# Masked dense attention followed by a graph attention adapter on 384 nodes

A Trainium2 kernel in raw Bass, and a series of changes to it. Each change is traced through the code, then its result is given.

The sync queue streams 61 weight chunks through three `w_raw` slots, and the scalar and vector queues split each into a high and a low part in a ring of four. The tensor queue forms each `product` from three matmuls in PSUM, for the projections, 16-head masked softmax attention, a down projection, four-head graph attention over 51 edge tiles and an up projection. The gpsimd queue scatters edge weights, edge counts and edge scores into DRAM tables with indirect DMAs and adds `bo` to the input rows in `xn`, which the vector queue later uses in `residual`. Many SBUF views lie on one 138 KiB arena and are reused over time. All order between queues, and between DMAs and the reuse of their bytes, comes from explicit semaphore waits.

## The inputs

The reference program's inputs, by name, type and shape:

~~~text
x: float32 [384, 1024]
src: int32 [6528]
dst: int32 [6528]
edge_type_5: int32 [6528]
L0_gnn_edge_type_weights: float32 [4]
L0_gnn_wq: float32 [1024, 1024]
L0_gnn_bq: float32 [1024]
L0_gnn_wk: float32 [1024, 1024]
L0_gnn_bk: float32 [1024]
L0_gnn_wv: float32 [1024, 1024]
L0_gnn_bv: float32 [1024]
L0_gnn_wiq: float32 [1024, 1024]
L0_gnn_biq: float32 [1024]
L0_gnn_wik: float32 [1024, 1024]
L0_gnn_bik: float32 [1024]
L0_gnn_wiv: float32 [1024, 1024]
L0_gnn_biv: float32 [1024]
L0_gnn_wo: float32 [1024, 1024]
L0_gnn_bo: float32 [1024]
L1_gnn_rms_w: float32 [1024]
L1_gnn_W_down: float32 [1024, 256]
L1_gnn_Wl: float32 [256, 256]
L1_gnn_Wr: float32 [256, 256]
L1_gnn_att: float32 [4, 64]
L1_gnn_W_up: float32 [256, 1024]
~~~

## The kernel

This version passes the check below. Parts that the changes do not touch are left out, as marked.

~~~python
from contextlib import ExitStack
import numpy as np
import concourse.bass as bass
from concourse import mybir
F32 = mybir.dt.float32
F32R = mybir.dt.float32r
I32 = mybir.dt.int32
U32 = mybir.dt.uint32
BF16 = mybir.dt.bfloat16
ALU = mybir.AluOpType
ACT = mybir.ActivationFunctionType
AX = mybir.AxisListType
P = 128
N = 384
NT = N // P
F = 1024
FT = F // P
H0, D0 = 16, 64
SCALE0 = 1.0 / 8.0
H1, D1 = 4, 64
HID = H1 * D1
HG = HID + H1
E = 6528
ET = E // P
GT = 3
EG = ET // GT
MASK_TILES = 30
MASK_LAG = 10
NN = N * N
FAR = -2.0e37
SLOPE = 0.2
EPS_LN = 1e-5
EPS_RMS = 1e-6
EPS_DEN = 1e-16
V0, V2_, K0, K2_, Q0, Q2_, O0, DOWN, LR, UP, CHUNKS = 0, 8, 16, 24, 32, 40, 48, 56, 58, 59, 61
XP = 4
RAW = 3
RING = 4
AHEAD = 3
FT_ORDER = [6, 7, 0, 1, 2, 3, 4, 5]
BQ, BK, BV, BIQ, BIK, RMSW = range(6)
def evac_number(g):
    if g < V2_:
        return g
    if g < O0:
        return g - 8
    return 40 + g - DOWN
def gnn(nc, w_stream, xT, x, cols, biv, bo, etw, att, edges, srcL, dstL, out):
    ctx = ExitStack()
    with ctx:
        def sb(name, shape, dt):
            return ctx.enter_context(nc.sbuf_tensor(name, shape, dt))
        def sem(name):
            return ctx.enter_context(nc.semaphore(name))
        psum = ctx.enter_context(nc.psum_tensor("psum", [P, 8, 512], F32))
        bank = [psum[:, i, :] for i in range(8)]
        tab_mask = [nc.dram_tensor(f"tab_mask{i}", [NN + P, 1], F32, kind="Internal").ap() for i in range(2)]
        tab_count = nc.dram_tensor("tab_count", [NN + P, 1], F32, kind="Internal").ap()
        tab_score = [nc.dram_tensor(f"tab_score{i}", [NN + P, H1], F32, kind="Internal").ap() for i in range(2)]
        w_raw = sb("w_raw", [P, RAW, F], F32)
        w_hi = sb("w_hi", [P, RING, F], F32R)
        w_lo = sb("w_lo", [P, RING, F], F32R)
        xn = sb("xn", [P, NT, F], F32)
        colv = sb("colv", [P, 6, FT], F32)
        ident = sb("ident", [P, P], F32)
        ident_r = sb("ident_r", [P, P], F32R)
        later_mask = sb("later_mask", [P, P], BF16)
        node_id = sb("node_id", [P, NT], F32)
        dump_row = sb("dump_row", [P, 1], F32)
        self_idx = sb("self_idx", [P, NT], I32)
        w4 = sb("w4", [P, 4], F32)
        sp = sb("sp", [P, 4, 4], F32)
        ints = sb("ints", [P, 3, ET], I32)
        srcf = sb("srcf", [P, ET], F32)
        dstf = sb("dstf", [P, ET], F32)
        typf = sb("typf", [P, ET], F32)
        key0 = sb("key0", [P, ET], F32)
        key1 = sb("key1", [P, ET], F32)
        wedge = sb("wedge", [P, ET], F32)
        wtmp = sb("wtmp", [P, ET], F32)
        same = sb("same", [P, ET], F32)
        later = sb("later", [P, ET], F32)
        keep = sb("keep", [P, ET], F32)
        gap = sb("gap", [P, 2, ET], F32)
        idx0 = sb("idx0", [P, ET], I32)
        idx1 = sb("idx1", [P, ET], I32)
        neg_max = sb("neg_max", [P, H0, NT], F32)
        row_sum = sb("row_sum", [P, H0, NT], F32)
        inv_sum = sb("inv_sum", [P, H0, NT], F32)
# ... lines 90 to 96 left out
        K = 1024
        ARENA = 138 * K
        base = nc.sbuf_base
        ctx.enter_context(nc.sbuf_tensor("arena", [P, ARENA // 4], F32))
        def at(name, offset, shape, dt):
            return nc.alloc_sbuf_tensor_at(name, shape, dt, offset=base + offset)
# ... lines 103 to 112 left out
        q2_hi = at("q2_hi", 96 * K, [P, 2, N], F32R)
        q2_lo = at("q2_lo", 99 * K, [P, 2, N], F32R)
        s_buf = at("s_buf", 102 * K, [P, 2, NT, N], F32)
        pt_hi = at("pt_hi", 111 * K, [P, 2, NT, N], F32R)
        pt_lo = at("pt_lo", 120 * K, [P, 2, NT, N], F32R)
        mask = at("mask", 129 * K, [P, NT, N], F32)
        bias_row = at("bias_row", 134 * K, [P, F], F32)
        eq = at("eq", 96 * K, [P, 2, GT, P], BF16)
        eql = at("eql", 98 * K, [P, GT, P], BF16)
        eq_copy = at("eq_copy", 99 * K, [P, 2, GT, P], BF16)
        xT_raw = at("xT_raw", 102 * K, [P, FT, N], F32)
        diag = at("diag", 114 * K, [P, NT, N], F32)
        init_mask = at("init_mask", 119 * K, [P, NT, N], F32)
        far = at("far", 48 * K, [P, NN * H1 // P], F32)
        mask_more = at("mask_more", 102 * K, [P, NT, N], F32)
        onehot = at("onehot", 0, [P, 2, 2 * NT, GT * P], F32R)
        h_hi = at("h_hi", 18 * K, [P, 2, N], F32R)
        h_lo = at("h_lo", 21 * K, [P, 2, N], F32R)
        o2_hi = at("o2_hi", 0, [P, 2, N], F32R)
        o2_lo = at("o2_lo", 3 * K, [P, 2, N], F32R)
        b_hi = at("b_hi", 24 * K, [P, FT, N], F32R)
        b_lo = at("b_lo", 36 * K, [P, FT, N], F32R)
        src_row = at("src_row", 48 * K, [P, E], I32)
        dst_row = at("dst_row", 48 * K + 4 * E, [P, E], I32)
        lr_hi = at("lr_hi", 102 * K, [P, NT, 2, HG], F32R)
        lr_lo = at("lr_lo", 109 * K, [P, NT, 2, HG], F32R)
        xs = at("xs", 116 * K, [P, NT, F], F32)
        z_buf = at("z_buf", 116 * K, [P, 2, GT, HID], F32)
        za_buf = at("za_buf", 122 * K, [P, 2, GT, HID], F32)
        att_row = at("att_row", 134 * K, [P, HID], F32)
        sc0 = at("sc0", 24 * K, [P, NT, N * H1], F32)
        sc1 = at("sc1", 42 * K, [P, NT, N * H1], F32)
        p1 = at("p1", 60 * K, [P, NT, H1, N], F32)
        at_hi = at("at_hi", 78 * K, [P, 2, NT, N], F32R)
        at_lo = at("at_lo", 87 * K, [P, 2, NT, N], F32R)
        x_loaded = [sem(f"x_loaded{i}") for i in range(XP)]
        xn_loaded = sem("xn_loaded")
        small_loaded = sem("small_loaded")
        biv_loaded = sem("biv_loaded")
        bo_loaded = sem("bo_loaded")
        att_loaded = sem("att_loaded")
        w_loaded = [sem(f"w_loaded{i}") for i in range(RAW)]
        w_hi_ready = sem("w_hi_ready")
        w_lo_ready = sem("w_lo_ready")
        xhi_ready = sem("xhi_ready")
# ... lines 158 to 192 left out
        t_done = sem("t_done")
        pt_hi_ready = sem("pt_hi_ready")
        pt_lo_ready = sem("pt_lo_ready")
        av_done = sem("av_done")
        oT_hi_ready = sem("oT_hi_ready")
        oT_lo_ready = sem("oT_lo_ready")
        out0_done = sem("out0_done")
        out0_part = sem("out0_part")
        var_ready = sem("var_ready")
        std_ready = sem("std_ready")
        xs_ready = sem("xs_ready")
        bt_done = sem("bt_done")
        b_hi_ready = sem("b_hi_ready")
        b_lo_ready = sem("b_lo_ready")
        lr_done = sem("lr_done")
        g_ready = sem("g_ready")
        lr_hi_ready = sem("lr_hi_ready")
        lr_lo_ready = sem("lr_lo_ready")
        rows_loaded = sem("rows_loaded")
        onehot_ready = sem("onehot_ready")
        msg_done = sem("msg_done")
        z_ready = sem("z_ready")
        z_used = sem("z_used")
        score_ready = sem("score_ready")
        score_put = [sem(f"score_put{i}") for i in range(2)]
        scores_loaded = [sem(f"scores_loaded{r}") for r in range(NT)]
        max1_ready = sem("max1_ready")
        exp1_done = sem("exp1_done")
        sum1_ready = sem("sum1_ready")
        p1_ready = sem("p1_ready")
        t1_done = sem("t1_done")
        at_hi_ready = sem("at_hi_ready")
        at_lo_ready = sem("at_lo_ready")
        av1_done = sem("av1_done")
        o2_hi_ready = sem("o2_hi_ready")
        o2_lo_ready = sem("o2_lo_ready")
        up_done = sem("up_done")
        x2_ready = sem("x2_ready")
        stored = sem("stored")
        block = ctx.enter_context(nc.Block())
        def tile_ahead(h):
            return 1 if h == 0 else h // 2 + 1 if h % 2 == 1 and 1 < h < H0 - 1 else None
        def rows(h):
            return slice(64 * (h % 2), 64 * (h % 2) + 64)
        def xT_raw_sum(i):
            return xT_raw[:].rearrange("p k n -> p (k n)")[:, 512 * i:512 * i + 512]
        def wait_used(eng, g):
            if V2_ <= g < K0:
                eng.wait_ge(v2_done, g - V2_ + 1 if g < K0 - 1 else FT + NT - 1)
            elif O0 <= g < O0 + RING:
                eng.wait_ge(out0_part, g - O0 + 1)
            elif O0 + RING <= g < DOWN:
                eng.wait_ge(out0_done, 2 * NT)
            elif g == LR:
                eng.wait_ge(lr_done, NT)
            else:
                eng.wait_ge(proj_done, evac_number(g) + 1)
        @block.sync
        def _(eng):
            def load_chunk(g):
                if g >= RAW:
                    eng.wait_ge(w_hi_ready, g - RAW + 1)
                    eng.wait_ge(w_lo_ready, g - RAW + 1)
                eng.dma_start(w_raw[:, g % RAW, :], w_stream[g]).then_inc(w_loaded[g % RAW], 16)
            for c in range(XP):
                s = slice(2 * c, 2 * c + 2)
                eng.dma_start(xT_raw[:, s, :], xT[:, s, :]).then_inc(x_loaded[c], 16)
                if c == 0:
                    load_chunk(0)
                    eng.dma_start(ints[:], edges).then_inc(small_loaded, 16)
                    eng.dma_start(w4[:], etw.partition_broadcast(P)).then_inc(small_loaded, 16)
                    eng.dma_start(colv[:], cols).then_inc(small_loaded, 16)
            load_chunk(1)
            for g in range(2, CHUNKS):
                if g == V2_ + 1:
                    eng.dma_start(bias_row[:], biv.partition_broadcast(P)).then_inc(biv_loaded, 16)
                if g == V2_ + 2:
                    eng.wait_ge(consts, 3)
                    eng.dma_start(tab_count[0:NN, :].rearrange("(r p m) o -> p r (m o)", p=P, m=N), diag[:]) \
                       .then_inc(count_filled, 16)
                    eng.dma_start(tab_count[NN:NN + P, :], diag[:, 0, 0:1]).then_inc(count_filled, 16)
                if V2_ + 4 <= g < V2_ + 6:
                    eng.wait_ge(far_ready, 1)
                    eng.dma_start(tab_score[g - V2_ - 4][0:NN, :].rearrange("(p m) h -> p (m h)", p=P), far[:]) \
                       .then_inc(score_filled, 16)
                if g == V2_ + 6:
                    eng.dma_start(xn[:], x.rearrange("(r p) f -> p r f", p=P)).then_inc(xn_loaded, 16)
                if g == K0 + 7:
                    eng.wait_ge(v2_sum, 6)
                    eng.dma_start(bias_row[:], bo.partition_broadcast(P)).then_inc(bo_loaded, 16)
                load_chunk(g)
                if g == DOWN + 1:
                    eng.wait_ge(av_done, H0)
                    eng.dma_start(src_row[:], srcL.partition_broadcast(P)).then_inc(rows_loaded, 16)
                    eng.dma_start(dst_row[:], dstL.partition_broadcast(P)).then_inc(rows_loaded, 16)
                    eng.wait_ge(xb_ready, 1)
                    eng.dma_start(att_row[:], att.partition_broadcast(P)).then_inc(att_loaded, 16)
            for i in range(2):
                eng.wait_ge(score_put[i], 16 * ((ET + NT + 1 - i) // 2))
            eng.wait_ge(msg_done, GT * (EG + 1))
            for r in range(NT):
                for sc, tab in zip((sc0, sc1), tab_score):
                    eng.dma_start(sc[:, r, :], tab[r * P * N:(r + 1) * P * N, :].rearrange("(p s) h -> p (s h)", p=P)) \
                       .then_inc(scores_loaded[r], 16)
            for r in range(NT):
                eng.wait_ge(x2_ready, r + 1)
                eng.dma_start(out[r * P:(r + 1) * P, :], xn[:, r, :]).then_inc(stored, 16)
            eng.wait_ge(stored, 16 * NT)
        @block.gpsimd
        def _(eng):
# ... lines 303 to 321 left out
            eng.dma_start(tab_mask[1][0:NN, :].rearrange("(p m) o -> p (m o)", p=P), far[:, 0:NN // P]) \
               .then_inc(tab_filled, 16)
            eng.memset(far[:, NN // P:], FAR).then_inc(far_ready, 1)
            eng.wait_ge(init_ready, 1)
            eng.dma_start(tab_mask[0][0:NN, :].rearrange("(r p m) o -> p r (m o)", p=P, m=N), init_mask[:]) \
               .then_inc(tab_filled, 16)
            eng.wait_ge(tab_filled, 32)
            for step in range(MASK_LAG + ET - MASK_TILES):
                for i, t in enumerate((step, MASK_TILES + step - MASK_LAG)):
                    first, end = (0, MASK_TILES) if i == 0 else (MASK_TILES, ET)
                    if not first <= t < end:
                        continue
                    eng.wait_ge(idx_ready, t // GT + 1)
                    if t > first:
                        eng.wait_ge(mask_put[i], 16 * (t - first))
                    eng.indirect_dma_start(tab_mask[i], bass.IndirectOffsetOnAxis(ap=idx0[:, t:t + 1].bitcast(U32), axis=0),
                                           wedge[:, t:t + 1], None).then_inc(mask_put[i], 16)
            eng.wait_ge(mask_put[0], 16 * MASK_TILES)
            eng.wait_ge(mask_put[1], 16 * (ET - MASK_TILES))
            eng.wait_ge(v2_lo_ready, 6)
            for i, dst in enumerate((mask, mask_more)):
                eng.dma_start(dst[:], tab_mask[i][0:NN, :].rearrange("(r p m) o -> p r (m o)", p=P, m=N)) \
                   .then_inc(mask_loaded, 16)
            eng.wait_ge(xn_loaded, 16)
            eng.wait_ge(bo_loaded, 16)
            for r in range(NT):
                ins = eng.tensor_tensor(xn[:, r, :], xn[:, r, :], bias_row[:], ALU.add)
            ins.then_inc(xb_ready, 1)
            eng.wait_ge(count_filled, 32)
            eng.wait_ge(same_ready, EG)
            for t in range(ET):
                if t >= 1:
                    eng.wait_ge(count_put, 16 * t)
                eng.indirect_dma_start(tab_count, bass.IndirectOffsetOnAxis(ap=idx1[:, t:t + 1].bitcast(U32), axis=0),
                                       same[:, t:t + 1], None, compute_op=ALU.add).then_inc(count_put, 16)
            eng.wait_ge(count_put, 16 * ET)
            eng.dma_start(count[:], tab_count[0:NN, :].rearrange("(r p m) o -> p r (m o)", p=P, m=N)) \
               .then_inc(count_loaded, 16)
            eng.wait_ge(score_filled, 32)
            for t in range(NT + ET):
                if t % GT == 0:
                    eng.wait_ge(score_ready, t // GT + 1)
                if t >= 2:
                    eng.wait_ge(score_put[t % 2], 16 * (t // 2))
                ix = self_idx[:, t:t + 1] if t < NT else idx1[:, t - NT:t - NT + 1]
                eng.indirect_dma_start(tab_score[t % 2], bass.IndirectOffsetOnAxis(ap=ix.bitcast(U32), axis=0),
                                       score_e[:, t, :], None).then_inc(score_put[t % 2], 16)
        @block.scalar
        def _(eng):
            def split(g):
                if g >= CHUNKS:
                    return
                eng.wait_ge(w_loaded[g % RAW], 16 * (g // RAW + 1))
                if g >= RING:
                    wait_used(eng, g - RING)
                eng.activation(w_hi[:, g % RING, :], w_raw[:, g % RAW, :], ACT.Copy).then_inc(w_hi_ready, 1)
            def evac(g, dst, bias):
                n = evac_number(g)
                eng.wait_ge(proj_done, n + 1)
                eng.activation(dst, bank[n % 2][:, 0:N], ACT.Identity, bias=bias).then_inc(evac_hi, 1)
            def count_same(j):
                eng.wait_ge(eq_ready, j + 1)
                if j >= 2:
                    eng.wait_ge(same_ready, j - 1)
                for i in range(GT):
                    t = GT * j + i
                    ins = eng.activation(eq_copy[:, j % 2, i, :], eq[:, j % 2, i, :], ACT.Copy, accum_out=same[:, t:t + 1])
                ins.then_inc(same_ready, 1)
            for c in range(XP):
                s = slice(2 * c, 2 * c + 2)
# ... lines 392 to 402 left out
            for g in range(V0, V2_):
                split(g + AHEAD)
                evac(g, a_hi[:, g - V0, :], colv[:, BV, g - V0:g - V0 + 1])
                if g > V0:
                    count_same(g - V0 - 1)
            for g in range(V2_, K0):
                split(g + AHEAD)
                count_same(g - V0 - 1)
            for i, g in enumerate(range(K0, K2_)):
                split(g + AHEAD)
                if i < 6:
                    eng.wait_ge(v2_sum, i + 1)
                    r, c = divmod(i, 2)
                    eng.activation(v2_hi[:, r, 512 * c:512 * c + 512], xT_raw_sum(i), ACT.Copy).then_inc(v2_hi_ready, 1)
                evac(g, a_hi[:, g - K0, :], colv[:, BK, g - K0:g - K0 + 1])
                if g - V0 - 1 < EG:
                    count_same(g - V0 - 1)
            eng.wait_ge(tab_filled, 32)
            eng.wait_ge(score_filled, 32)
            for g in range(K2_, Q0):
                split(g + AHEAD)
                evac(g, k2_hi[:, g - K2_, :], colv[:, BIK, g - K2_:g - K2_ + 1])
            for g in range(Q0, Q2_):
                split(g + AHEAD)
                evac(g, a_hi[:, g - Q0, :], colv[:, BQ, g - Q0:g - Q0 + 1])
            split(Q2_ + AHEAD)
            evac(Q2_, q2_hi[:, 0, :], colv[:, BIQ, 0:1])
            def out_hi(k):
                eng.wait_ge(av_done, k + 1)
                eng.activation(oT_hi[rows(k), k // 2, :], bank[7][rows(k), 0:N], ACT.Copy).then_inc(oT_hi_ready, 1)
            def prob_hi(k, i):
                c = NT * k + i
                eng.wait_ge(t_done, c + 1)
                eng.activation(pt_hi[:, k % 2, i, :], bank[5 + c % 2][:, 0:N], ACT.Copy).then_inc(pt_hi_ready, 1)
            def exponential(h, r):
                eng.wait_ge(s_ready, NT * h + r + 1)
                eng.activation(s_buf[:, h % 2, r, :], s_buf[:, h % 2, r, :], ACT.Exp, scale=-1.0,
                               bias=neg_max[:, h, r:r + 1], accum_out=row_sum[:, h, r:r + 1]).then_inc(exp_done, 1)
# ... lines 441 to 470 left out
            for f in range(2):
                eng.wait_ge(proj_done, evac_number(DOWN + f) + 1)
                eng.activation(h_hi[:, f, :], bank[6 + f][:, 0:N], ACT.Copy).then_inc(evac_hi, 1)
            split(UP + 1)
            for r in range(NT):
                eng.wait_ge(lr_done, r + 1)
                eng.activation(lr_hi[:, r, :, 0:HID], bank[2 + r].rearrange("p (s f) -> p s f", s=2), ACT.Copy) \
                   .then_inc(lr_hi_ready, 1)
# ... lines 479 to 488 left out
            def exponential1(r):
                eng.wait_ge(max1_ready, r + 1)
                for h in range(H1):
                    eng.activation(p1[:, r, h, :], sc0[:, r, :].rearrange("p (s h) -> p h s", h=H1)[:, h, :], ACT.Exp,
                                   bias=m1[:, r, 1, h:h + 1]).then_inc(exp1_done, 1)
            def normalise1(r):
                eng.wait_ge(sum1_ready, r + 1)
                for h in range(H1):
                    eng.activation(p1[:, r, h, :], p1[:, r, h, :], ACT.Copy, scale=m1[:, r, 3, h:h + 1]).then_inc(p1_ready, 1)
# ... lines 498 to 519 left out
        def _(eng):
            steps = [0]
            def link(ins):
                steps[0] += 1
                ins.then_inc(dve_step, 1)
                eng.wait_ge(dve_step, steps[0])
            def split(g):
                if g >= CHUNKS:
                    return
                eng.wait_ge(w_hi_ready, g + 1)
                eng.tensor_tensor(w_lo[:, g % RING, :], w_raw[:, g % RAW, :], w_hi[:, g % RING, :].bitcast(F32),
                                  ALU.subtract).then_inc(w_lo_ready, 1)
            def evac(g, dst, hi, bias):
                n = evac_number(g)
                eng.wait_ge(evac_hi, n + 1)
                eng.scalar_tensor_tensor(out=dst, in0=bank[n % 2][:, 0:N], scalar=bias, in1=hi.bitcast(F32),
                                         op0=ALU.add, op1=ALU.subtract).then_inc(evac_lo, 1)
            def dedupe(j):
                if j >= EG:
# ... lines 539 to 553 left out
                eng.tensor_scalar(idx0[:, s], gap[:, 0, s], dump_row[:, 0:1], None, ALU.add)
                eng.tensor_scalar(idx1[:, s], gap[:, 1, s], dump_row[:, 0:1], None, ALU.add).then_inc(idx_ready, 1)
            for c in range(XP):
                s = slice(2 * c, 2 * c + 2)
# ... lines 558 to 566 left out
            eng.scalar_tensor_tensor(out=key0[:], in0=srcf[:], scalar=float(N), in1=dstf[:], op0=ALU.mult,
                                     op1=ALU.add).then_inc(keys_ready, 1)
            link(eng.scalar_tensor_tensor(out=key1[:], in0=dstf[:], scalar=float(N), in1=srcf[:], op0=ALU.mult,
                                          op1=ALU.add))
# ... lines 571 to 581 left out
            eng.scalar_tensor_tensor(out=init_mask[:], in0=diag[:], scalar=sp[:, 2, 3:4], in1=init_mask[:],
                                     op0=ALU.mult, op1=ALU.add).then_inc(init_ready, 1)
            eng.tensor_scalar(gap[:, 0, :], key0[:], dump_row[:, 0:1], None, ALU.subtract)
            eng.tensor_scalar(gap[:, 1, :], key1[:], dump_row[:, 0:1], None, ALU.subtract)
# ... lines 586 to 597 left out
            def v2_add(i):
                r, c = divmod(i, 2)
                eng.wait_ge(v2_done, FT + r)
                eng.tensor_tensor(xT_raw_sum(i), bank[i], bias_row[:, 512 * c:512 * c + 512], ALU.add).then_inc(v2_sum, 1)
            def v2_low(i):
                r, c = divmod(i, 2)
                eng.wait_ge(v2_hi_ready, i + 1)
                eng.tensor_tensor(v2_lo[:, r, 512 * c:512 * c + 512], xT_raw_sum(i),
                                  v2_hi[:, r, 512 * c:512 * c + 512].bitcast(F32), ALU.subtract).then_inc(v2_lo_ready, 1)
            eng.wait_ge(biv_loaded, 16)
            v2_add(0)
            v2_add(1)
            for i, g in enumerate(range(K0, K2_)):
                split(g + AHEAD)
                dedupe(g - V0 - 1)
                if i + 2 < 6:
                    v2_add(i + 2)
                if 1 <= i <= 6:
                    v2_low(i - 1)
                evac(g, a_lo[:, g - K0, :], a_hi[:, g - K0, :], colv[:, BK, g - K0:g - K0 + 1])
            eng.wait_ge(tab_filled, 32)
            eng.wait_ge(score_filled, 32)
            for g in range(K2_, Q0):
                split(g + AHEAD)
                evac(g, k2_lo[:, g - K2_, :], k2_hi[:, g - K2_, :], colv[:, BIK, g - K2_:g - K2_ + 1])
            for g in range(Q0, Q2_):
                split(g + AHEAD)
                evac(g, a_lo[:, g - Q0, :], a_hi[:, g - Q0, :], colv[:, BQ, g - Q0:g - Q0 + 1])
                if Q2_ - NT <= g:
                    r = g - Q2_ + NT
                    eng.wait_ge(mask_loaded, 32)
                    link(eng.scalar_tensor_tensor(out=mask[:, r, :], in0=mask_more[:, r, :], scalar=FAR, in1=mask[:, r, :],
                                                  op0=ALU.is_equal, op1=ALU.mult))
                    link(eng.scalar_tensor_tensor(out=mask_more[:, r, :], in0=mask_more[:, r, :], scalar=FAR,
                                                  in1=mask_more[:, r, :], op0=ALU.not_equal, op1=ALU.mult))
                    link(eng.tensor_tensor(mask[:, r, :], mask[:, r, :], mask_more[:, r, :], ALU.add))
            split(Q2_ + AHEAD)
            evac(Q2_, q2_lo[:, 0, :], q2_hi[:, 0, :], colv[:, BIQ, 0:1])
            def out_lo(k):
                eng.wait_ge(oT_hi_ready, k + 1)
                eng.tensor_tensor(oT_lo[rows(k), k // 2, :], bank[7][rows(k), 0:N],
                                  oT_hi[rows(k), k // 2, :].bitcast(F32), ALU.subtract).then_inc(oT_lo_ready, 1)
            def prob_lo(k, i):
                c = NT * k + i
                eng.wait_ge(pt_hi_ready, c + 1)
                eng.tensor_tensor(pt_lo[:, k % 2, i, :], bank[5 + c % 2][:, 0:N], pt_hi[:, k % 2, i, :].bitcast(F32),
                                  ALU.subtract).then_inc(pt_lo_ready, 1)
            def score(h, r):
                eng.wait_ge(qk_done, NT * h + r + 1)
                eng.tensor_tensor_reduce(s_buf[:, h % 2, r, :], bank[2 + r][:, 0:N], mask[:, r, :], -SCALE0,
                                         -FAR, ALU.add, ALU.min, neg_max[:, h, r:r + 1]).then_inc(s_ready, 1)
            for h in range(H0 + 1):
                if h >= 2:
# ... lines 651 to 662 left out
                if h < H0:
                    eng.wait_ge(exp_done, NT * (h + 1))
                    link(eng.reciprocal(inv_sum[:, h, :], row_sum[:, h, :]))
                    for r in range(NT):
                        ins = eng.tensor_scalar(s_buf[:, h % 2, r, :], s_buf[:, h % 2, r, :], inv_sum[:, h, r:r + 1],
                                                None, ALU.mult)
                    ins.then_inc(p_ready, 1)
                if (t := tile_ahead(h)) is not None:
                    evac(Q2_ + t, q2_lo[:, t % 2, :], q2_hi[:, t % 2, :], colv[:, BIQ, t:t + 1])
# ... lines 672 to 676 left out
            def residual(r, done):
                for c in range(2):
                    eng.wait_ge(done, 2 * r + c + 1)
                    s = slice(512 * c, 512 * c + 512)
                    link(eng.tensor_tensor(xn[:, r, s], bank[2 * r + c], xn[:, r, s], ALU.add))
                    ins = eng.bn_stats(stats[:, r, c, :], xn[:, r, s])
                link(ins)
                link(eng.bn_aggr(mv[:, r, :], stats[:, r, :, :]))
            eng.wait_ge(xb_ready, 1)
            for r in range(NT):
                residual(r, out0_done)
                link(eng.tensor_scalar(st1[:, r, 0:1], mv[:, r, 1:2], EPS_LN, None, ALU.add))
                eng.scalar_tensor_tensor(out=st1[:, r, 1:2], in0=st1[:, r, 0:1], scalar=EPS_RMS, in1=mv[:, r, 1:2],
                                         op0=ALU.mult, op1=ALU.add).then_inc(var_ready, 1)
                eng.wait_ge(std_ready, r + 1)
                link(eng.reciprocal(st1[:, r, 4:6], st1[:, r, 2:4]))
# ... lines 693 to 696 left out
            def onehots(g):
                if g >= EG:
                    return
                if g >= 2:
                    eng.wait_ge(msg_done, GT * g)
                for s, row in enumerate((src_row, dst_row)):
                    for r in range(NT):
                        ins = eng.tensor_scalar(onehot[:, g % 2, NT * s + r, :], row[:, GT * P * g:GT * P * (g + 1)],
                                                node_id[:, r:r + 1], None, ALU.is_equal)
                ins.then_inc(onehot_ready, 1)
            for n, ft in enumerate(FT_ORDER):
                eng.wait_ge(b_hi_ready, n + 1)
# ... lines 709 to 712 left out
            for f in range(2):
                eng.wait_ge(evac_hi, evac_number(DOWN + f) + 1)
                eng.tensor_tensor(h_lo[:, f, :], bank[6 + f][:, 0:N], h_hi[:, f, :].bitcast(F32),
                                  ALU.subtract).then_inc(evac_lo, 1)
            eng.wait_ge(att_loaded, 16)
            for r in range(NT):
# ... lines 719 to 721 left out
                eng.tensor_reduce(g_att[:, r, :], za_buf[:, 0, 0:2, :].rearrange("p s (h d) -> p (s h) d", h=H1),
                                  AX.X, ALU.add).then_inc(g_ready, 1)
                eng.wait_ge(lr_hi_ready, 2 * r + 2)
                eng.tensor_tensor(lr_lo[:, r, :, 0:HID], bank[2 + r].rearrange("p (s f) -> p s f", s=2),
# ... lines 726 to 735 left out
            for g in range(EG + 1):
# ... lines 737 to 739 left out
                ins = eng.tensor_tensor(za_buf[:, g % 2, :, :], z_buf[:, g % 2, :, :],
                                        att_row[:].unsqueeze(1).to_broadcast([P, GT, HID]), ALU.mult)
                ins.then_inc(z_used, 1)
                eng.wait_ge(z_used, g + 1)
                link(eng.tensor_reduce(score_e[:, GT * g:GT * g + GT, :],
# ... lines 745 to 749 left out
            def maxima1(r):
                eng.wait_ge(scores_loaded[r], 32)
                link(eng.tensor_tensor(sc0[:, r, :], sc0[:, r, :], sc1[:, r, :], ALU.max))
                link(eng.tensor_reduce(m1[:, r, 0, :], sc0[:, r, :].rearrange("p (s h) -> p h s", h=H1), AX.X, ALU.max))
                eng.tensor_scalar(m1[:, r, 1, :], m1[:, r, 0, :], -1.0, None, ALU.mult).then_inc(max1_ready, 1)
            def sums1(r):
                for h in range(H1):
                    eng.wait_ge(exp1_done, H1 * r + h + 1)
                    ins = eng.tensor_tensor_reduce(p1[:, r, h, :], p1[:, r, h, :], count[:, r, :], 1.0, 0.0,
                                                   ALU.mult, ALU.add, m1[:, r, 2, h:h + 1])
                link(ins)
                link(eng.tensor_scalar(m1[:, r, 2, :], m1[:, r, 2, :], EPS_DEN, None, ALU.add))
                eng.reciprocal(m1[:, r, 3, :], m1[:, r, 2, :]).then_inc(sum1_ready, 1)
# ... lines 763 to 781 left out
            for r in range(NT):
                residual(r, up_done)
                eng.tensor_scalar(st1[:, r, 0:1], mv[:, r, 1:2], EPS_LN, None, ALU.add).then_inc(var_ready, 1)
                eng.wait_ge(std_ready, NT + r + 1)
                link(eng.reciprocal(st1[:, r, 4:5], st1[:, r, 2:3]))
# ... lines 787 to 789 left out
        def _(eng):
            def product(dst, a, b, start, stop):
                eng.matmul(dst, a[0], b[0], start=start, stop=False)
                eng.matmul(dst, a[0], b[1], start=False, stop=False)
                return eng.matmul(dst, a[1], b[0], start=False, stop=stop)
            def chunk(g, f):
                return w_hi[:, g % RING, f], w_lo[:, g % RING, f]
            def wait_chunk(g):
                eng.wait_ge(w_hi_ready, g + 1)
                eng.wait_ge(w_lo_ready, g + 1)
            def free_bank(g):
                n = evac_number(g)
                if n >= 2:
                    eng.wait_ge(evac_lo, n - 1)
            def project(g, src, kts, inputs_evac=None):
                b = bank[evac_number(g) % 2][:, 0:N]
                for kt in kts:
                    if inputs_evac is not None:
                        eng.wait_ge(evac_lo, inputs_evac + kt + 1)
                    mm = product(b, chunk(g, slice(kt * P, kt * P + P)), (src[0][:, kt, :], src[1][:, kt, :]),
                                 kt == 0, kt == FT - 1)
                if kts[-1] == FT - 1:
                    mm.then_inc(proj_done, 1)
            def keyrows(j):
                if j >= EG:
                    return
                if j >= 2:
                    eng.wait_ge(idx_ready, j - 1)
                for i in range(GT):
                    t = GT * j + i
                    mm = eng.matmul(bank[6 + j % 2][:, P * i:P * i + P], key0[:, t:t + 1].to_broadcast([P, P]), ident[:],
                                    start=True, stop=True)
                mm.then_inc(keyrow_ready, 1)
            every = list(range(FT))
            for g in range(V0, V2_):
# ... lines 825 to 834 left out
                keyrows(g - V0)
            eng.wait_ge(evac_lo, FT)
            for g in range(V2_, K0):
                kt = g - V2_
# ... lines 839 to 846 left out
            for g in range(K0, K2_):
                wait_chunk(g)
                if g < K0 + 2:
                    eng.wait_ge(v2_sum, g - K0 + 1)
                else:
                    free_bank(g)
# ... lines 853 to 858 left out
            for g in range(Q0, Q2_):
                wait_chunk(g)
                free_bank(g)
                project(g, (xT_hi, xT_lo), every)
            wait_chunk(Q2_)
            free_bank(Q2_)
            project(Q2_, (a_hi, a_lo), every, evac_number(Q0))
            eng.wait_ge(v2_lo_ready, 6)
            eng.wait_ge(idx_ready, EG)
            def scores(h):
                t = h // 2
                eng.wait_ge(evac_lo, evac_number(Q2_) + t + 1)
                for r in range(NT):
                    if h >= 1:
                        eng.wait_ge(s_ready, NT * (h - 1) + r + 1)
                    q = (q2_hi[rows(h), t % 2, r * P:r * P + P], q2_lo[rows(h), t % 2, r * P:r * P + P])
                    product(bank[2 + r][:, 0:N], q, (k2_hi[rows(h), t, :], k2_lo[rows(h), t, :]), True, True) \
                        .then_inc(qk_done, 1)
            def turn(k, i):
                c = NT * k + i
                if i == 0:
                    eng.wait_ge(p_ready, k + 1)
                if c >= 2:
                    eng.wait_ge(pt_lo_ready, c - 1)
                for r in range(NT):
                    mm = eng.transpose(bank[5 + c % 2][:, r * P:r * P + P], s_buf[:, k % 2, r, i * P:i * P + P], ident[:])
                mm.then_inc(t_done, 1)
            def weigh(k):
                if k >= 1:
                    eng.wait_ge(oT_lo_ready, k)
                c = slice(k // 2 * P, k // 2 * P + P)
                for i in range(NT):
                    eng.wait_ge(pt_lo_ready, NT * k + i + 1)
                    mm = product(bank[7][:, 0:N], (v2_hi[:, i, c], v2_lo[:, i, c]),
                                 (pt_hi[:, k % 2, i, :], pt_lo[:, k % 2, i, :]), i == 0, i == NT - 1)
                mm.then_inc(av_done, 1)
            def output_part(kt, r, halves=range(2)):
                a = (oT_hi[:, kt, r * P:r * P + P], oT_lo[:, kt, r * P:r * P + P])
                for c in halves:
                    mm = product(bank[2 * r + c], a, chunk(O0 + kt, slice(512 * c, 512 * c + 512)), kt == 0, kt == FT - 1)
                return mm
            for h in range(H0 + 1):
# ... lines 901 to 907 left out
                if h == 0:
                    wait_chunk(Q2_ + 1)
                    free_bank(Q2_ + 1)
                    project(Q2_ + 1, (a_hi, a_lo), every)
                elif 2 <= h < H0 - 2:
                    t = h // 2 + 1
                    if h % 2 == 0:
                        wait_chunk(Q2_ + t)
                        free_bank(Q2_ + t)
                    project(Q2_ + t, (a_hi, a_lo), every[4 * (h % 2):4 * (h % 2) + 4])
                if h >= 1:
                    weigh(h - 1)
                if h == H0 - 1:
                    for kt in range(RING):
                        wait_chunk(O0 + kt)
                        output_part(kt, 0)
            for kt in range(RING):
# ... lines 925 to 927 left out
            for r in range(NT):
                for c in range(2):
                    for kt in range(RING, FT):
                        if r == 0 and c == 0:
                            wait_chunk(O0 + kt)
                            eng.wait_ge(oT_lo_ready, 2 * kt + 2)
                        mm = output_part(kt, r, [c])
                    mm.then_inc(out0_done, 1)
            for ready, tiles in ((1, [(0, 6), (0, 7), (0, 0), (0, 1)]),
# ... lines 937 to 939 left out
                for r, ft in tiles:
                    mm = eng.transpose(bank[ft][:, r * P:r * P + P], xs[:, r, ft * P:ft * P + P], ident[:])
                    if r == NT - 1:
                        mm.then_inc(bt_done, 1)
            wait_chunk(DOWN)
            wait_chunk(DOWN + 1)
            for n, kt in enumerate(FT_ORDER):
                for f in range(2):
                    eng.wait_ge(b_lo_ready, min(n + 1 + f, FT))
                    mm = product(bank[6 + f][:, 0:N], chunk(DOWN + f, slice(kt * P, kt * P + P)),
                                 (b_hi[:, kt, :], b_lo[:, kt, :]), n == 0, n == FT - 1)
                    if n == FT - 1:
                        mm.then_inc(proj_done, 1)
            wait_chunk(LR)
            eng.wait_ge(b_lo_ready, FT)
            for r in range(NT):
                for f in range(2):
                    eng.wait_ge(evac_lo, evac_number(DOWN) + f + 1)
                    mm = product(bank[2 + r], (h_hi[:, f, r * P:r * P + P], h_lo[:, f, r * P:r * P + P]),
                                 chunk(LR, slice(512 * f, 512 * f + 512)), f == 0, f == 1)
                mm.then_inc(lr_done, 1)
            eng.wait_ge(ident_ready, 1)
            for g in range(EG + 1):
# ... lines 963 to 980 left out
            for h in range(H1 + 1):
# ... lines 982 to 990 left out
                if h >= 1:
# ... lines 992 to 999 left out
                    mm.then_inc(av1_done, 1)
            wait_chunk(UP + 1)
            eng.wait_ge(o2_lo_ready, H1)
            for r in range(NT):
# ... lines 1004 to 1008 left out
def kernel(**inputs):
# ... lines 1010 to 1012 left out
    def by_out_tile(wT):
        i, o = wT.shape
        return wT.reshape(i // P, P, o // P, P).transpose(2, 1, 0, 3).reshape(o // P, P, -1)
    def by_in_tile(wT):
        return wT.reshape(wT.shape[0] // P, P, -1)
# ... lines 1018 to 1037 left out
    args = [nc.dram_tensor(f"in_{k}", v.shape, mybir.dt.from_np(v.dtype), kind="ExternalInput").ap()
            for k, v in arrays.items()]
    out = nc.dram_tensor("out_x", (N, F), F32, kind="ExternalOutput").ap()
# ... lines 1041 to 1044 left out
~~~

## The check

Each version is built for the chip and then run in the instruction-level simulator with its race detector on. The run must end, and the outputs must be finite and agree with the reference within bounds. A version can fail by a data race (a PSUM bank conflict among them), a semaphore race, a deadlock, NaN or inf, wrong values, a read of memory that it has not written, or a refusal by the build. The simulator fills memory that was never written with NaN and refuses most reads of bytes that still belong to an earlier tile.

## Change 1, to the kernel above

~~~diff
--- before.py
+++ after.py
@@ -277,7 +277,7 @@
                        .then_inc(score_filled, 16)
                 if g == V2_ + 6:
                     eng.dma_start(xn[:], x.rearrange("(r p) f -> p r f", p=P)).then_inc(xn_loaded, 16)
-                if g == K0 + 7:
+                if g == Q0:
                     eng.wait_ge(v2_sum, 6)
                     eng.dma_start(bias_row[:], bo.partition_broadcast(P)).then_inc(bo_loaded, 16)
                 load_chunk(g)
~~~

The change moves the load of `bo` into `bias_row` on the sync queue from the step `g == K0 + 7` to the step `g == Q0`. Two things are to be checked: whether every `v2_add` has read `biv` from `bias_row` before the load overwrites it, and whether the sync queue can reach `g == Q0` without needing any work that itself waits for `bo_loaded`.

`bias_row` first holds `biv`. Its readers are the vector queue's `v2_add(0)`, `v2_add(1)` and then `v2_add(i + 2)` for `i` from 0 to 3. Each ends in `.then_inc(v2_sum, 1)`, so `v2_sum` reaches 6 only when all six have completed. The moved block keeps `eng.wait_ge(v2_sum, 6)` ahead of the load, so no read of `biv` is outstanding when `bo` arrives.

Just before step 32 the sync queue runs `load_chunk(31)`, which waits for `w_hi_ready` at 29, hence for `split(28)` in the scalar queue's step `g = 25`. By then that queue has passed `eng.wait_ge(v2_sum, i + 1)` with `i = 5`, so the moved wait is already met.

On gpsimd the wait for `bo_loaded` stands behind `far_ready`, the `tab_filled` fills and both `mask_loaded` transfers, so the steps up to 32 get these without `bo`. The addition behind it raises `xb_ready`, which sync needs only after `load_chunk(57)` and vector only before `residual`. No circle closes.

Verdict: it passes the check.

Result: the version passed the check.

## Change 2, on top of change 1

~~~diff
--- before.py
+++ after.py
@@ -24,8 +24,8 @@
 ET = E // P
 GT = 3
 EG = ET // GT
-MASK_TILES = 30
-MASK_LAG = 10
+MASK_TILES = 26
+MASK_LAG = 13
 NN = N * N
 FAR = -2.0e37
 SLOPE = 0.2
@@ -358,6 +358,11 @@
             eng.dma_start(count[:], tab_count[0:NN, :].rearrange("(r p m) o -> p r (m o)", p=P, m=N)) \
                .then_inc(count_loaded, 16)
             eng.wait_ge(score_filled, 32)
+            eng.wait_ge(xn_loaded, 16)
+            eng.wait_ge(bo_loaded, 16)
+            for r in range(NT):
+                ins = eng.tensor_tensor(xn[:, r, :], xn[:, r, :], bias_row[:], ALU.add)
+            ins.then_inc(xb_ready, 1)
             for t in range(NT + ET):
                 if t % GT == 0:
                     eng.wait_ge(score_ready, t // GT + 1)
~~~

The change sets `MASK_TILES` to 26 and `MASK_LAG` to 13, and inserts an addition of `bias_row` to `xn` before the gpsimd score loop. Two things are to be checked: whether the two mask streams together scatter each of the `ET` tiles exactly once, and whether `xn` holds `x` plus `bo` exactly once when `residual` reads it.

With 26 and 13 the mask loop runs 13 + 51 - 26 = 38 steps. Stream 0 takes `t = step` from 0 to 25. Stream 1 takes `t = 13 + step`, admitted from step 13 to step 37, which is 26 to 50. That makes 26 + 25 = 51 scatters, each tile once, and the closing waits of 416 and 400 match.

The loop over `r` behind the `mask_loaded` transfers remains. It writes `xn` and raises `xb_ready`. The inserted loop reads the same rows. Between them gpsimd waits for `count_filled`, `same_ready`, `count_put`, `score_filled`, `xn_loaded` and `bo_loaded`. None is raised by the first additions, and a DMA issued after them does not show them complete. The second read of `xn` is unordered against the first write, a data race.

Each Q7 core re-reads its own sixteen partitions, and the Trainium skill's GPSIMD page names a hazard only for another core's, so the missing wait breaks the detector's rule. The second fault, a further addition of `bias_row` to `xn`, gives wrong values on a chip too.

Verdict: it fails with a data race.

Result: the version failed with a data race.

~~~text
RaceCondition: Single-core race (core 0)
READ(xn) without proper synchronization with prior op WRITE(xn) which is Pool instruction #74, but this READ is only synchronized with Pool instructions through #19.
Prior Instruction I-601 :  PL TensorTensor wait:S[bo_loaded]>=16 out=[dt.float32@xn_set:[[3072, 128], [1, 1024]]] in=[dt.float32@xn_set:[[3072, 128], [1, 1024]], dt.float32@bias_row_65_set:[[1024, 128], [1, 1024]]] op=AluOpType.add 
Current Instruction I-814 :  PL TensorTensor wait:S[bo_loaded]>=16 out=[dt.float32@xn_set:[[3072, 128], [1, 1024]]] in=[dt.float32@xn_set:[[3072, 128], [1, 1024]], dt.float32@bias_row_65_set:[[1024, 128], [1, 1024]]] op=AluOpType.add 
~~~

## Change 3, on top of change 1

~~~diff
--- before.py
+++ after.py
@@ -24,8 +24,8 @@
 ET = E // P
 GT = 3
 EG = ET // GT
-MASK_TILES = 30
-MASK_LAG = 10
+MASK_TILES = 26
+MASK_LAG = 13
 NN = N * N
 FAR = -2.0e37
 SLOPE = 0.2
@@ -342,11 +342,6 @@
             for i, dst in enumerate((mask, mask_more)):
                 eng.dma_start(dst[:], tab_mask[i][0:NN, :].rearrange("(r p m) o -> p r (m o)", p=P, m=N)) \
                    .then_inc(mask_loaded, 16)
-            eng.wait_ge(xn_loaded, 16)
-            eng.wait_ge(bo_loaded, 16)
-            for r in range(NT):
-                ins = eng.tensor_tensor(xn[:, r, :], xn[:, r, :], bias_row[:], ALU.add)
-            ins.then_inc(xb_ready, 1)
             eng.wait_ge(count_filled, 32)
             eng.wait_ge(same_ready, EG)
             for t in range(ET):
@@ -358,6 +353,11 @@
             eng.dma_start(count[:], tab_count[0:NN, :].rearrange("(r p m) o -> p r (m o)", p=P, m=N)) \
                .then_inc(count_loaded, 16)
             eng.wait_ge(score_filled, 32)
+            eng.wait_ge(xn_loaded, 16)
+            eng.wait_ge(bo_loaded, 16)
+            for r in range(NT):
+                ins = eng.tensor_tensor(xn[:, r, :], xn[:, r, :], bias_row[:], ALU.add)
+            ins.then_inc(xb_ready, 1)
             for t in range(NT + ET):
                 if t % GT == 0:
                     eng.wait_ge(score_ready, t // GT + 1)
@@ -417,7 +417,6 @@
                 evac(g, a_hi[:, g - K0, :], colv[:, BK, g - K0:g - K0 + 1])
                 if g - V0 - 1 < EG:
                     count_same(g - V0 - 1)
-            eng.wait_ge(tab_filled, 32)
             eng.wait_ge(score_filled, 32)
             for g in range(K2_, Q0):
                 split(g + AHEAD)
@@ -615,7 +614,6 @@
                 if 1 <= i <= 6:
                     v2_low(i - 1)
                 evac(g, a_lo[:, g - K0, :], a_hi[:, g - K0, :], colv[:, BK, g - K0:g - K0 + 1])
-            eng.wait_ge(tab_filled, 32)
             eng.wait_ge(score_filled, 32)
             for g in range(K2_, Q0):
                 split(g + AHEAD)
~~~

The change resets the mask constants, moves the `bias_row` addition behind the count scatters, and removes the `tab_filled` waits on the scalar and vector queues. Two things are to be checked: whether gpsimd reaches the moved addition without needing work that waits for `xb_ready`, and whether the `tab_mask` fills have finished reading `far` and `init_mask` before anything overwrites those bytes.

Ahead of the moved addition gpsimd waits for `count_filled`, `score_filled`, `xn_loaded` and `bo_loaded` from sync steps 10 to 32, `same_ready` at 17 from scalar's `count_same`, and its own `count_put`. The waits for `xb_ready` come later, after `load_chunk(57)` on sync and before `residual` on vector. This place holds.

`far` is 18 KiB at `48 * K`; the `tab_mask[1]` fill reads its first 1152 columns and raises `tab_filled`. During the `K2_` loop, eight 12 KiB operands fill the 96 KiB below `96 * K`: `xT`, `a`, `v2` and `k2`, each high and low. The first six are written before the `score_filled` wait, with `far` still in use, so its bytes pass to `k2`, high part first as in every printed pair.

Of the DMAs that read `far`, scalar's first `k2_hi` evacuation now waits only for those that raise `score_filled`. Those wait for `far_ready`, raised by a memset queued after the `tab_mask[1]` fill was issued, not completed. gpsimd's own `tab_filled` wait orders its scatters, not scalar. The write to `k2_hi` is unordered against the DMA's read of `far`: a data race.

Verdict: it fails with a data race.

Result: the version failed with a data race.

~~~text
RaceCondition: Single-core race (core 0)
WRITE(k2_hi_55) without proper synchronization with prior op READ(far_72) that updates tab_filled to 16, but this WRITE only waited on tab_filled >= 0. The prior op is SDMA packets on SWDGE queue 0 (qPoolDynamic) engines 0,1,2,3,4,5,6,7,8,9,10,11,12,13,14,15 (#0 on engine 0).
Prior Instruction I-336 :  PL DMACopy wait:S[consts]>=3 out=[dt.float32@tab_mask1_set:[[1152, 128], [1, 1152]]] in=[dt.float32@far_72_set:[[4608, 128], [1, 1152]]] queue=qPoolDynamic mode=Copy oob_is_err=True cce_op=AluOpType.bypass single_packet=False ant_dge_precooked=False  update:S[tab_filled]+=16
[cut]
~~~

## Change 4, on top of change 1

~~~diff
--- before.py
+++ after.py
@@ -24,8 +24,8 @@
 ET = E // P
 GT = 3
 EG = ET // GT
-MASK_TILES = 30
-MASK_LAG = 10
+MASK_TILES = 26
+MASK_LAG = 13
 NN = N * N
 FAR = -2.0e37
 SLOPE = 0.2
@@ -205,11 +205,14 @@
         b_hi_ready = sem("b_hi_ready")
         b_lo_ready = sem("b_lo_ready")
         lr_done = sem("lr_done")
+        ya_ready = sem("ya_ready")
         g_ready = sem("g_ready")
         lr_hi_ready = sem("lr_hi_ready")
         lr_lo_ready = sem("lr_lo_ready")
         rows_loaded = sem("rows_loaded")
+        square_ready = sem("square_ready")
         onehot_ready = sem("onehot_ready")
+        onehot_last_ready = sem("onehot_last_ready")
         msg_done = sem("msg_done")
         z_ready = sem("z_ready")
         z_used = sem("z_used")
@@ -227,6 +230,7 @@
         o2_hi_ready = sem("o2_hi_ready")
         o2_lo_ready = sem("o2_lo_ready")
         up_done = sem("up_done")
+        norm_ready = sem("norm_ready")
         x2_ready = sem("x2_ready")
         stored = sem("stored")
         block = ctx.enter_context(nc.Block())
@@ -236,6 +240,23 @@
             return slice(64 * (h % 2), 64 * (h % 2) + 64)
         def xT_raw_sum(i):
             return xT_raw[:].rearrange("p k n -> p (k n)")[:, 512 * i:512 * i + 512]
+        def w_slot(w, wo, down, g):
+            if DOWN <= g < LR:
+                return down[:, g - DOWN, :]
+            if O0 + RING <= g < DOWN - 1:
+                return wo[:, g - O0 - RING, :]
+            return w[:, (O0 if g == DOWN - 1 else g) % RING, :]
+        def wait_free(eng, g):
+            if DOWN <= g < LR:
+                eng.wait_ge(av_done, H0)
+            elif g == UP + 1:
+                wait_used(eng, O0 + RING)
+            elif O0 + RING <= g < DOWN - 1:
+                wait_used(eng, Q2_ + FT - 1)
+            elif g == DOWN - 1:
+                wait_used(eng, O0)
+            elif g >= RING:
+                wait_used(eng, g - RING)
         def wait_used(eng, g):
             if V2_ <= g < K0:
                 eng.wait_ge(v2_done, g - V2_ + 1 if g < K0 - 1 else FT + NT - 1)
@@ -243,8 +264,6 @@
                 eng.wait_ge(out0_part, g - O0 + 1)
             elif O0 + RING <= g < DOWN:
                 eng.wait_ge(out0_done, 2 * NT)
-            elif g == LR:
-                eng.wait_ge(lr_done, NT)
             else:
                 eng.wait_ge(proj_done, evac_number(g) + 1)
         @block.sync
@@ -342,11 +361,6 @@
             for i, dst in enumerate((mask, mask_more)):
                 eng.dma_start(dst[:], tab_mask[i][0:NN, :].rearrange("(r p m) o -> p r (m o)", p=P, m=N)) \
                    .then_inc(mask_loaded, 16)
-            eng.wait_ge(xn_loaded, 16)
-            eng.wait_ge(bo_loaded, 16)
-            for r in range(NT):
-                ins = eng.tensor_tensor(xn[:, r, :], xn[:, r, :], bias_row[:], ALU.add)
-            ins.then_inc(xb_ready, 1)
             eng.wait_ge(count_filled, 32)
             eng.wait_ge(same_ready, EG)
             for t in range(ET):
@@ -358,6 +372,11 @@
             eng.dma_start(count[:], tab_count[0:NN, :].rearrange("(r p m) o -> p r (m o)", p=P, m=N)) \
                .then_inc(count_loaded, 16)
             eng.wait_ge(score_filled, 32)
+            eng.wait_ge(xn_loaded, 16)
+            eng.wait_ge(bo_loaded, 16)
+            for r in range(NT):
+                ins = eng.tensor_tensor(xn[:, r, :], xn[:, r, :], bias_row[:], ALU.add)
+            ins.then_inc(xb_ready, 1)
             for t in range(NT + ET):
                 if t % GT == 0:
                     eng.wait_ge(score_ready, t // GT + 1)
~~~

The change resets the mask constants, moves the `bias_row` addition behind the count scatters, drops the `LR` branch of `wait_used`, and declares four semaphores and two helpers. Two things are to be checked: whether every reachable call of `wait_used` still waits for the last reader of its chunk, and whether gpsimd reaches the moved addition without needing work that waits for `xb_ready`.

Scalar's `split` returns for `g >= CHUNKS` and below that, from `g = RING` on, calls `wait_used(eng, g - RING)`, so the argument runs from 0 to 60 - 4 = 56. `LR` is 58, outside that range. For 56 the last branch waits for `proj_done` at `evac_number(56) + 1` = 41, raised by the final product on chunk 56. The `V2_` and `O0` branches are untouched. The helper `wait_free` passes at most 59 - 4 = 55, and the diff adds no call to it. Every reachable wait keeps its reader.

Before the moved addition gpsimd needs `count_filled` at 32 from sync step 10, `same_ready` at 17 from `count_same(0)` to `count_same(16)`, its own `count_put`, then `score_filled`, `xn_loaded` and `bo_loaded` from sync steps 12 to 32. Sync waits for `xb_ready` only after `load_chunk(57)`, and vector only before `residual`. The score loop, which needs vector's later work, stands behind the addition. No circle forms.

The mask streams cover tiles 0 to 25 and 26 to 50 in 38 steps, with closing waits of 416 and 400.

Verdict: it passes the check.

Result: the version passed the check.

## Change 5, on top of change 4

~~~diff
--- before.py
+++ after.py
@@ -205,7 +205,6 @@
         b_hi_ready = sem("b_hi_ready")
         b_lo_ready = sem("b_lo_ready")
         lr_done = sem("lr_done")
-        ya_ready = sem("ya_ready")
         g_ready = sem("g_ready")
         lr_hi_ready = sem("lr_hi_ready")
         lr_lo_ready = sem("lr_lo_ready")
@@ -296,7 +295,7 @@
                        .then_inc(score_filled, 16)
                 if g == V2_ + 6:
                     eng.dma_start(xn[:], x.rearrange("(r p) f -> p r f", p=P)).then_inc(xn_loaded, 16)
-                if g == Q0:
+                if g == K0 + 7:
                     eng.wait_ge(v2_sum, 6)
                     eng.dma_start(bias_row[:], bo.partition_broadcast(P)).then_inc(bo_loaded, 16)
                 load_chunk(g)
~~~

The change deletes the semaphore `ya_ready` and moves the load of `bo` into `bias_row` from `g == Q0` to `g == K0 + 7`. Two things are to be checked: whether the sync queue's wait for `v2_sum` at that step holds back no chunk that the six `v2_add` calls need, and whether `bias_row` keeps `bo` until the gpsimd addition has read it.

Step `K0 + 7` is 23, so chunks 0 to 22 have been issued when sync waits for `v2_sum` at 6. `v2_add(5)` is called in vector's `K0` loop at `i = 3`, that is `g = 19`, behind `split(22)`. That split needs `w_hi_ready` at 23, raised by scalar's `split(22)` in its own step 19, and chunk 22 is already on its way. Scalar's waits ahead of that split, `v2_sum` at 1 to 3, are met by `v2_add(0)` to `v2_add(2)`. Scalar and vector each first ask for chunk 23 at their own `i = 4`, and `v2_add(5)` needs nothing that stands behind that on either queue. The six increments arrive without it.

`bias_row` takes 4 KiB at `134 * K`. `mask` ends at 133.5 KiB, below it, and `att_row` starts on the same offset. Sync loads `att_row` only after `eng.wait_ge(xb_ready, 1)`. That increment rides on the last of gpsimd's three additions, which themselves wait for `bo_loaded`. So `bo` is read before `att` replaces it.

`ya_ready` was only declared in the version it starts from, so its deletion removes no increment and no wait.

Verdict: it passes the check.

Result: the version passed the check.

## Change 6, on top of change 1

~~~diff
--- before.py
+++ after.py
@@ -66,6 +66,7 @@
         ident_r = sb("ident_r", [P, P], F32R)
         later_mask = sb("later_mask", [P, P], BF16)
         node_id = sb("node_id", [P, NT], F32)
+        neg_last_id = sb("neg_last_id", [P, 1], F32)
         dump_row = sb("dump_row", [P, 1], F32)
         self_idx = sb("self_idx", [P, NT], I32)
         w4 = sb("w4", [P, 4], F32)
@@ -125,6 +126,10 @@
         init_mask = at("init_mask", 119 * K, [P, NT, N], F32)
         far = at("far", 48 * K, [P, NN * H1 // P], F32)
         mask_more = at("mask_more", 102 * K, [P, NT, N], F32)
+        wo_hi = at("wo_hi", 24 * K, [P, 3, F], F32R)
+        wo_lo = at("wo_lo", 36 * K, [P, 3, F], F32R)
+        down_hi = at("down_hi", 99 * K, [P, 2, F], F32R)
+        down_lo = at("down_lo", 107 * K, [P, 2, F], F32R)
         onehot = at("onehot", 0, [P, 2, 2 * NT, GT * P], F32R)
         h_hi = at("h_hi", 18 * K, [P, 2, N], F32R)
         h_lo = at("h_lo", 21 * K, [P, 2, N], F32R)
@@ -139,6 +144,7 @@
         xs = at("xs", 116 * K, [P, NT, F], F32)
         z_buf = at("z_buf", 116 * K, [P, 2, GT, HID], F32)
         za_buf = at("za_buf", 122 * K, [P, 2, GT, HID], F32)
+        square = at("square", 128 * K, [P, 2, GT * P], F32)
         att_row = at("att_row", 134 * K, [P, HID], F32)
         sc0 = at("sc0", 24 * K, [P, NT, N * H1], F32)
         sc1 = at("sc1", 42 * K, [P, NT, N * H1], F32)
@@ -205,7 +211,9 @@
         b_hi_ready = sem("b_hi_ready")
         b_lo_ready = sem("b_lo_ready")
         lr_done = sem("lr_done")
+        ya_ready = sem("ya_ready")
         g_ready = sem("g_ready")
+        g_hi_ready = sem("g_hi_ready")
         lr_hi_ready = sem("lr_hi_ready")
         lr_lo_ready = sem("lr_lo_ready")
         rows_loaded = sem("rows_loaded")
@@ -342,11 +350,6 @@
             for i, dst in enumerate((mask, mask_more)):
                 eng.dma_start(dst[:], tab_mask[i][0:NN, :].rearrange("(r p m) o -> p r (m o)", p=P, m=N)) \
                    .then_inc(mask_loaded, 16)
-            eng.wait_ge(xn_loaded, 16)
-            eng.wait_ge(bo_loaded, 16)
-            for r in range(NT):
-                ins = eng.tensor_tensor(xn[:, r, :], xn[:, r, :], bias_row[:], ALU.add)
-            ins.then_inc(xb_ready, 1)
             eng.wait_ge(count_filled, 32)
             eng.wait_ge(same_ready, EG)
             for t in range(ET):
@@ -358,6 +361,11 @@
             eng.dma_start(count[:], tab_count[0:NN, :].rearrange("(r p m) o -> p r (m o)", p=P, m=N)) \
                .then_inc(count_loaded, 16)
             eng.wait_ge(score_filled, 32)
+            eng.wait_ge(xn_loaded, 16)
+            eng.wait_ge(bo_loaded, 16)
+            for r in range(NT):
+                ins = eng.tensor_tensor(xn[:, r, :], xn[:, r, :], bias_row[:], ALU.add)
+            ins.then_inc(xb_ready, 1)
             for t in range(NT + ET):
                 if t % GT == 0:
                     eng.wait_ge(score_ready, t // GT + 1)
~~~

The change declares `neg_last_id`, several arena views and two semaphores, and moves the addition of `bias_row` to `xn` behind the count scatters on gpsimd. Two things are to be checked: whether the new declarations fit in SBUF and leave the contents of existing buffers undisturbed, and whether gpsimd reaches the moved addition without needing work that waits for `xb_ready`.

The one new allocation, `neg_last_id`, is 4 bytes per partition. `w_raw`, `w_hi`, `w_lo`, `xn` and the arena take 194 KiB, and the small buffers printed beside them about 5.5 KiB. `count`, three rows of 384 fp32, adds 4.5 KiB, and `score_e`, 54 groups of four, under 1 KiB. The Trainium skill's SBUF page gives about 208 KiB usable. `base` is read just before the arena is allocated, so all views shift together. The new views span 24 to 48, 99 to 115 and 128 to 131 KiB, inside 138. A view only names an address, and the diff adds no instruction that writes through one, so the buffers they overlap keep their contents.

Ahead of the moved addition gpsimd waits for `count_filled`, `score_filled`, `xn_loaded` and `bo_loaded`, from sync steps 10 to 32, for `same_ready` at 17 from scalar's `count_same` calls, and for its own `count_put`. Sync needs `xb_ready` only after `load_chunk(57)`, vector only before `residual`. The score loop, fed by vector's later work, follows the addition, so nothing waits in a circle.

Verdict: it passes the check.

Result: the version passed the check.
